# A change to a kernel

A Trainium2 kernel in raw Bass. Each change is traced through the code before it is run; then its result is given, and at the end why.

## The inputs

From the reference program:

~~~python
kernel_name = 'mk_adaln_attn_ffn_d1_seqx_r4_2ea6de'
~~~

The reference program's inputs, by name, type and shape:

~~~text
x: float32 [8, 256, 1024]
itok_B_0_23: int32 [8]
itok_B_3_7: int32 [8]
L0_cond_W: float32 [1024, 1024]
L0_cond_b: float32 [1024]
L0_cond_lora_As: float32 [32, 1024, 16]
L0_cond_lora_Bs: float32 [32, 16, 1024]
L0_attn_w_q: float32 [1024, 1024]
L0_attn_w_k: float32 [1024, 256]
L0_attn_w_v: float32 [1024, 256]
L0_attn_w_o: float32 [1024, 1024]
L0_cond2_weight: float32 [8, 1024, 1024]
L0_ffn_router_w: float32 [4, 1024]
L0_ffn_A: float32 [4, 16, 1024]
L0_ffn_B: float32 [4, 1024, 16]
~~~

## The kernel

This version passes the check below. Parts that the changes do not touch are left out, as marked.

~~~python
from contextlib import ExitStack
import numpy as np
import concourse.bass as bass
from concourse import mybir
P = 128
B, T, D = 8, 256, 1024
KT = D // P
H, G, HD = 32, 8, 32
HG = H // G
NKV = G * HD
NQKV = D + 2 * NKV
R = 16
LORA_SCALE = 2.0
E = 4
ER = E * R
EC = ER + E
FFN_SCALE = 4.0
T2 = 2 * T
PAIRS = B // 2
# ... lines 20 to 26 left out
BLOCKS = ["k0", "q0", "q1", "q2", "v0", "v1", "q3", "k1", "q4", "q5", "q6", "q7"]
NB = len(BLOCKS)
CHUNKS = 3
CB = NB // CHUNKS
# ... lines 31 to 33 left out
def f(ap):
    return ap.bitcast(F32)
# ... lines 36 to 39 left out
R1 = R0 + 32768
R2 = R1 + 22528
# ... lines 42 to 44 left out
    def at(name, shape, dt, offset):
        return nc.alloc_sbuf_tensor_at(name, shape, dt, offset=offset)
    return at
def fold_stage(nc, sem, at, ctx, wq, id_sb, idx_sb, ones, W, Wqkv, bias, lora_BT, ident, idx, idx2_sb, idx2,
               b_scratch, bb_scratch):
    st = Stage()
    w_hi, w_lo = at("w_hi", [P, KT, D], F32R, R0), at("w_lo", [P, KT, D], F32R, R1)
    w_raw = at("w_raw", [P, KT, D], F32, R1)
    q_hi, q_lo = at("q_hi", [P, KT, 512], F32R, R1 + 32768), at("q_lo", [P, KT, 512], F32R, R1 + 49152)
    q_raw = at("q_raw", [P, KT, 512], F32, R1 + 49152)
    bt_hi, bt_lo = at("bt_hi", [P, KT, B, R], F32R, R1 + 65536), at("bt_lo", [P, KT, B, R], F32R, R1 + 69632)
    bt_raw = at("bt_raw", [P, B, KT, R], F32, R1 + 73728)
    bp = at("bp", [P, 2, 512], F32R, R1 + 73728)
    acc = at("acc", [P, 512], F32, R1 + 77824)
    brow = at("brow", [2, 512], F32R, R1 + 77824)
# ... lines 60 to 63 left out
    q_landed = [sem(f"q_landed{k}") for k in range(KT)]
# ... lines 65 to 73 left out
    st.w_used, st.tile_done, st.id_landed, st.idx_landed = w_used, tile_done, id_landed, idx_landed
    st.b_used, st.bias_done, st.bp_stored, st.brow_stored = b_used, bias_done, bp_stored, brow_stored
    st.tile_lo, st.bp_done, st.brow_done, st.ones_set = tile_lo, bp_done, brow_done, ones_set
    def by_batch(ap):
        return ap.rearrange("p k b r -> p b k r")
    def bank(j, m):
        return (m + 2 * j) % 8
    def sync(sp, ahead):
        def load_q(j, k):
            sp.dma_start(q_raw[:, k], Wqkv[k * P:(k + 1) * P, j * 512:(j + 1) * 512]).then_inc(q_landed[k], 16)
# ... lines 84 to 92 left out
        for j in range(CHUNKS):
# ... lines 94 to 102 left out
            for part in range(2):
                sp.dma_start(b_scratch[part, :, cols], f(bp[:, part])).then_inc(bp_stored, 16)
            sp.wait_ge(brow_done, j + 1)
            sp.dma_start(bb_scratch[:, cols], f(brow[:])).then_inc(brow_stored, 16)
    def gpsimd(pool):
        pool.memset(ones[:], 1.0).then_inc(ones_set, 1)
        pool.wait_ge(idx_landed, 32)
        for b in range(B):
            slot = pool.value_load(idx_sb[0:1, b:b + 1], min_val=0, max_val=31)
            pool.dma_start(bt_raw[:, b], lora_BT[bass.ds(slot, 1)].rearrange("s p k r -> p (s k) r")
                           ).then_inc(bt_landed, 16)
    def scalar(act, ahead):
        def split_q(j, k):
            act.wait_ge(q_landed[k], 16 * (j + 1))
            nc.scalar.activation(q_hi[:, k], q_raw[:, k], ACT.Copy).then_inc(q_hi_done, 1)
        for k in range(KT):
            split_q(0, k)
            act.wait_ge(w_landed[k], 16)
            nc.scalar.activation(w_hi[:, k], w_raw[:, k], ACT.Copy).then_inc(w_hi_done, 1)
        act.wait_ge(bt_landed, 16 * B)
        nc.scalar.activation(by_batch(bt_hi[:]), bt_raw[:], ACT.Copy).then_inc(bt_hi_done, 1)
        for j in range(CHUNKS):
            if j == CHUNKS - 1:
                ahead(act, False)
            for m in range(KT):
                act.wait_ge(tile_done, KT * j + m + 1)
                nc.scalar.activation(wq[:, CB * j:CB * (j + 1), 0, m * P:(m + 1) * P],
                                     psF[:, bank(j, m)].rearrange("p (u c) -> p u c", u=CB),
                                     ACT.Copy).then_inc(tile_hi, 1)
# ... lines 132 to 139 left out
            nc.scalar.activation(bp[:, 0], psF[:, bank(j, 0)], ACT.Copy).then_inc(bp_hi_done, 1)
            act.wait_ge(bias_done, j + 1)
            nc.scalar.activation(brow[:], psF[0:2, bank(j, 1)], ACT.Copy).then_inc(brow_hi_done, 1)
    def vector(dve, ahead):
        def split_q(j, k):
            dve.wait_ge(q_hi_done, KT * j + k + 1)
            dve.tensor_tensor(q_lo[:, k], q_raw[:, k], f(q_hi[:, k]), ALU.subtract).then_inc(q_lo_done, 1)
        def accumulate(j):
# ... lines 148 to 151 left out
            for k in range(KT):
                dve.wait_ge(q_lo_done, KT * j + k + 1)
                for part, q in enumerate((q_hi, q_lo)):
                    n = 2 * (KT * j + k) + part
                    if k == 0 and part == 0:
# ... lines 157 to 161 left out
        for k in range(KT):
            split_q(0, k)
            dve.wait_ge(w_hi_done, k + 1)
            dve.tensor_tensor(w_lo[:, k], w_raw[:, k], f(w_hi[:, k]), ALU.subtract).then_inc(w_lo_done, 1)
        dve.wait_ge(bt_hi_done, 1)
        dve.tensor_tensor(by_batch(bt_lo[:]), bt_raw[:], by_batch(f(bt_hi[:])), ALU.subtract).then_inc(bt_lo_done, 1)
        dve.wait_ge(id_landed, 16)
        for j in range(CHUNKS):
# ... lines 170 to 172 left out
            for m in range(KT):
                dve.wait_ge(tile_hi, KT * j + m + 1)
                units, cols = slice(CB * j, CB * (j + 1)), slice(m * P, (m + 1) * P)
                dve.tensor_tensor(wq[:, units, 1, cols], psF[:, bank(j, m)].rearrange("p (u c) -> p u c", u=CB),
                                  f(wq[:, units, 0, cols]), ALU.subtract).then_inc(tile_lo, 1)
# ... lines 178 to 183 left out
            dve.tensor_tensor(bp[:, 1], psF[:, bank(j, 0)], f(bp[:, 0]), ALU.subtract).then_inc(bp_done, 1)
            dve.wait_ge(brow_hi_done, j + 1)
            dve.scalar_tensor_tensor(brow[:], f(brow[:]), id_sb[0:2, 1:2], psF[0:2, bank(j, 1)],
                                     ALU.mult, ALU.subtract).then_inc(brow_done, 1)
    def tensor(pe):
        def first_row_tile():
            for i, (w, q) in enumerate(((w_hi, q_hi), (w_hi, q_lo), (w_lo, q_hi))):
# ... lines 191 to 193 left out
                elif i == 1:
# ... lines 195 to 197 left out
                for m in range(KT):
                    pe.matmul(psF[:, bank(0, m)], w[:, 0, m * P:(m + 1) * P], q[:, 0], start=(i == 0), stop=False)
        for j in range(CHUNKS):
            for k in range(KT):
# ... lines 202 to 207 left out
                for m in range(KT):
                    if j and k == 0:
                        if m < 6:
                            pe.wait_ge(tile_lo, KT * (j - 1) + m + 3)
                        elif m == 6:
# ... lines 213 to 215 left out
                    for i, (w, q) in enumerate(((w_hi, q_hi), (w_hi, q_lo), (w_lo, q_hi))):
                        mm = pe.matmul(psF[:, bank(j, m)], w[:, k, m * P:(m + 1) * P], q[:, k],
# ... lines 218 to 225 left out
            for k in range(KT):
                for i, (b, q) in enumerate(((bt_hi, q_hi), (bt_hi, q_lo), (bt_lo, q_hi))):
                    mm = pe.matmul(psF[:, bank(j, 0)], b[:, k].rearrange("p b r -> p (b r)"), q[:, k],
# ... lines 229 to 234 left out
            pe.matmul(psF[0:2, bank(j, 1)], ones[:, 0:2], acc[:], start=True, stop=True).then_inc(bias_done, 1)
    st.sync, st.gpsimd, st.scalar, st.vector, st.tensor = sync, gpsimd, scalar, vector, tensor
    return st
WORK = [
    ([], ["q2:0-4"]),
    (["v0"], ["q2:4-8"]),
# ... lines 241 to 262 stand in the diff
def work(n, part):
    for w in FIRST.get(n, WORK[n % STEPS])[part] if n < N else []:
        p = n // STEPS + (w[0] == "+")
        u, _, ks = w.lstrip("+").partition(":")
        first, end = (int(v) for v in ks.split("-")) if ks else (0, KT)
        if p < PAIRS:
# ... lines 269 to 292 stand in the diff
    u_stack = at("u_stack", [98, T2], F32R, R1 + 14336)
    b_stack = at("b_stack", [98, NQKV], F32R, R1 + 16384)
    k_stack = at("k_stack", [98, 2, G, T], F32R, R2)
    q_stack = at("q_stack", [98, QS, 2, HG, T], F32R, R2 + 16384)
    probs = at("probs", [P, KK, HG * T], F32, R2 + 40960)
    v_sb = at("v_sb", [P, 2, KK, G, HD], F32, R2 + 49152)
    nmax_rows = at("nmax_rows", [16, 2, P], F32, R2 + 53248)
    o_sb = at("o_sb", [P, 2, T], F32, R2 + 54272)
    rden = at("rden", [P, T], F32, R2 + 56320)
    psP = ctx.enter_context(nc.psum_tensor("psP", [P, 2, 512], F32))
    psS = ctx.enter_context(nc.psum_tensor("psS", [P, 2, 512], F32))
    psT = ctx.enter_context(nc.psum_tensor("psT", [P, 2, 512], F32))
    psO = ctx.enter_context(nc.psum_tensor("psO", [P, 2, T], F32))
    psM = ctx.enter_context(nc.psum_tensor("psM", [P, 512], F32))
    x_landed = [sem(f"x_landed{k}") for k in range(KT)]
    x_hi_done, x_lo_done, x_used = sem("x_hi_done"), sem("x_lo_done"), sem("x_used")
    a_landed, a_hi_done, a_lo_done = sem("a_landed"), sem("a_hi_done"), sem("a_lo_done")
# ... lines 310 to 318 stand in the diff
    rows_landed = [sem(f"rows_landed{i}") for i in range(2)]
    st_done, exp_done = sem("st_done"), sem("exp_done")
    sum_done, pv_done, rden_done, o_copied = sem("sum_done"), sem("pv_done"), sem("rden_done"), sem("o_copied")
    o_stored = [sem(f"o_stored{i}") for i in range(2)]
    st.proj_done, st.proj_act, st.proj_dve, st.s_max = proj_done, proj_act, proj_dve, s_max
# ... lines 324 to 329 stand in the diff
    def bank(p, u):
        return unit(p, u) % 2
    def load_x(sp, p, k):
        if p:
            sp.wait_ge(x_used, KT * (p - 1) + k + 1)
        elif k < KT - 1:
            sp.wait_ge(before.w_used, k + 1)
        else:
            sp.wait_ge(before.tile_done, CHUNKS * KT)
        sp.dma_start(both(x_raw[:, k, 1]), xT[2 * p:2 * p + 2, :, k].rearrange("b p t -> p b t")).then_inc(x_landed[k], 16)
    def split_x_hi(act, p, k):
        act.wait_ge(x_landed[k], 16 * (p + 1))
        nc.scalar.activation(x[:, k, 0], x_raw[:, k, 1], ACT.Copy).then_inc(x_hi_done, 1)
    def split_x_lo(dve, p, k):
        dve.wait_ge(x_hi_done, KT * p + k + 1)
        dve.tensor_tensor(x[:, k, 1], x_raw[:, k, 1], f(x[:, k, 0]), ALU.subtract).then_inc(x_lo_done, 1)
    def split_a_hi(act, p):
        act.wait_ge(a_landed, 32 * (p + 1))
        if p == 0:
            act.wait_ge(filled, 1)
        for c in range(2):
            ins = nc.scalar.activation(a_stack[:, c, :, c * R:(c + 1) * R], a_raw[:, c], ACT.Copy)
        ins.then_inc(a_hi_done, 1)
    def split_a_lo(dve, p):
        dve.wait_ge(a_hi_done, p + 1)
        for c in range(2):
            ins = dve.tensor_tensor(a_stack[:, c, :, (2 + c) * R:(3 + c) * R], a_raw[:, c],
                                    f(a_stack[:, c, :, c * R:(c + 1) * R]), ALU.subtract)
        ins.then_inc(a_lo_done, 1)
# ... lines 359 to 366 left out
    def ahead_vector(dve, last):
        for k in [KT - 1] if last else range(KT - 1):
            split_x_lo(dve, 0, k)
        if not last:
            split_a_lo(dve, 0)
    def sync(sp):
        def load_b(p):
            if p:
                sp.wait_ge(proj_done, unit(p, "u"))
# ... lines 376 to 391 stand in the diff
            if 1 <= n <= N:
                _, _, c, slot = where(n - 1)
                sp.wait_ge(rows_done, n)
# ... lines 395 to 419 stand in the diff
        def load_a(p):
            for c in range(2):
                slot = pool.value_load(idx_sb[0:1, 2 * p + c:2 * p + c + 1], min_val=0, max_val=31)
                pool.dma_start(a_raw[:, c], lora_A[bass.ds(slot, 1)].rearrange("s p k r -> p (s k) r")
                               ).then_inc(a_landed, 16)
        pool.wait_ge(before.w_used, 6)
# ... lines 426 to 430 left out
        pool.wait_ge(before.bias_done, CHUNKS)
        pool.memset(f(k_stack[96:98]), 1.0).then_inc(filled, 1)
        for n in range(N):
            p, s = n // STEPS, n % STEPS
            if s == 2 and p + 1 < PAIRS:
                pool.wait_ge(u_lo_done, p + 1)
                load_a(p + 1)
            for hp in range(2):
                pool.wait_ge(exp_done, TILES * n + 2 * hp + 2)
                if n and hp == 0:
# ... lines 441 to 446 stand in the diff
            act.wait_ge(proj_done, unit(p, "u") + 1)
            nc.scalar.activation(u_t[:], psP[32:64, bank(p, "u")], ACT.Copy).then_inc(proj_act, 1)
            act.wait_ge(proj_dve, dve_unit(p, "u") + 1)
# ... lines 450 to 471 stand in the diff
            if p:
                act.wait_ge(pv_done, STEPS * p + c - 1)
            nc.scalar.activation(v_sb[:, c, t % 2], psP[:, bank(p, f"v{t}"), 0:NKV].rearrange("p (g d) -> p g d", g=G),
                                 ACT.Copy).then_inc(proj_act, 1)
# ... lines 476 to 483 stand in the diff
                act.wait_ge(pv_done, n)
            nc.scalar.activation(probs[:, i % 2, (i // 2) * 512:(i // 2 + 1) * 512], psT[:, i % 2],
                                 ACT.Exp, scale=ATT_SCALE).then_inc(exp_done, 1)
        def step(n):
            p, s = n // STEPS, n % STEPS
            more = n < N and p + 1 < PAIRS
# ... lines 490 to 507 stand in the diff
                exp(n - 2, 2)
# ... lines 509 to 518 stand in the diff
        act.wait_ge(filled, 3)
        for u in ("u", "k0", "q0"):
            evacuate(0, u)
# ... lines 522 to 548 stand in the diff
            dve.tensor_reduce(nmax[:, n % 2, 2 * hp:2 * hp + 2, qt], psS[:, i % 2].rearrange("p (h k) -> p h k", h=2),
                              AX.X, ALU.max, negate=True).then_inc(s_max, 1)
        def split_maxima(n):
            flat = nmax[:, n % 2].rearrange("p h q -> p (h q)")
            dve.wait_ge(s_max, TILES * (n + 1))
            dve.tensor_copy(nmax_parts[:, n % 2, 0:8], flat).then_inc(nmax_hi, 1)
            dve.wait_ge(nmax_hi, n + 1)
            dve.tensor_tensor(nmax_parts[:, n % 2, 8:16], flat, f(nmax_parts[:, n % 2, 0:8]),
                              ALU.subtract).then_inc(nmax_lo, 1)
# ... lines 558 to 561 left out
                dve.wait_ge(o_stored[n % 2], 16 * (n // 2))
            dve.wait_ge(rden_done, n + 1)
            dve.tensor_tensor(o_sb[:, n % 2], psO[:, 0], rden[:], ALU.mult).then_inc(o_copied, 1)
        def step(n):
            p, s = n // STEPS, n % STEPS
            more = n < N and p + 1 < PAIRS
# ... lines 568 to 577 stand in the diff
            if n < N:
# ... lines 579 to 594 stand in the diff
        dve.wait_ge(filled, 3)
        for u in ("u", "k0", "q0"):
            evacuate(0, u)
        for n in range(N + 3):
            step(n)
    def tensor(pe):
        def free(p, u):
            i = unit(p, u) - 2
            if i >= 0:
                pe.wait_ge(proj_act, i + 1)
                q, v = i // NS, SEQ[i % NS]
                if v in SEQ_DVE:
                    pe.wait_ge(proj_dve, dve_unit(q, v) + 1)
            else:
                pe.wait_ge(before.tile_lo, CHUNKS * KT)
        def project_u(p):
            free(p, "u")
            pe.wait_ge(a_lo_done, p + 1)
            out = psP[0:64, bank(p, "u")]
            for c in range(2):
                cols = slice(c * T, (c + 1) * T)
                for k in range(KT):
                    if c == 0:
                        pe.wait_ge(x_lo_done, KT * p + k + 1)
                    if k == 0:
                        pe.matmul(out[:, cols], a_stack[:, c, k], x[:, k, 0, cols], start=True, stop=False)
                    pe.matmul(out[0:32, cols], a_stack[:, c, k, 0:32], x[:, k, 1, cols], start=False, stop=False,
                              skip_group_check=True)
                    if k:
                        mm = pe.matmul(out[:, cols], a_stack[:, c, k], x[:, k, 0, cols], start=False,
                                       stop=(k == KT - 1))
            mm.then_inc(proj_done, 1)
        def low_rank_ready(p):
# ... lines 628 to 630 left out
        def project(p, u, first, end):
            if first == 0:
                free(p, u)
            i = BLOCKS.index(u)
            out = psP[:, bank(p, u)]
            for k in range(first, end):
                for n_, (w, part) in enumerate(((0, 0), (0, 1), (1, 0))):
                    mm = pe.matmul(out, wq[:, i, w, k * P:(k + 1) * P], x[:, k, part],
                                   start=(k == 0 and n_ == 0), stop=False)
                if u == "q7":
                    mm.then_inc(x_used, 1)
            if end == KT:
                if u == "k0":
                    low_rank_ready(p)
                pe.matmul(out, b_stack[:, i * P:(i + 1) * P], u_stack[:], start=False, stop=True).then_inc(proj_done, 1)
        def project_v(p, t):
            free(p, f"v{t}")
            i = BLOCKS.index("v0")
            out, toks = psP[:, bank(p, f"v{t}"), 0:NKV], slice(t * P, (t + 1) * P)
            for k in range(KT):
                for n_, (w, part) in enumerate(((0, 0), (0, 1), (1, 0))):
                    pe.matmul(out, x[:, k, part, toks], wq[:, i:i + 2, w, k * P:(k + 1) * P],
                              start=(k == 0 and n_ == 0), stop=False)
            pe.matmul(out, u_stack[:, toks], b_stack[:, i * P:(i + 2) * P], start=False, stop=True).then_inc(proj_done, 1)
        def run_work(n, part):
            for p, u, first, end in work(n, part):
                if u == "u":
                    project_u(p)
                elif u[0] == "v":
                    project_v(p, int(u[1]))
                else:
                    project(p, u, first, end)
            ahead.tensor(pe, n, part)
        def scores(n, i):
            p, g, c, slot = where(n)
            hp, qt = i // 2, i % 2
# ... lines 667 to 676 stand in the diff
                mm = pe.matmul(psS[:, i % 2, j * T:(j + 1) * T], q_stack[0:96, slot, c, 2 * hp + j, qt * P:(qt + 1) * P],
                               k_stack[0:96, c, g], start=True, stop=True)
            mm.then_inc(s_done, 1)
        def scores_t(n, i):
            p, g, c, slot = where(n)
            hp, kt = i // 2, i % 2
            if i == 0:
                pe.wait_ge(rows_landed[n % 2], 32 * (n // 2 + 1))
            if n or i >= 2:
                pe.wait_ge(exp_done, TILES * n + i - 1)
            pe.matmul(psT[:, kt], k_stack[0:98, c, g, kt * P:(kt + 1) * P],
                      q_stack[0:98, slot, c, 2 * hp:2 * hp + 2].rearrange("p h t -> p (h t)"),
                      start=True, stop=True).then_inc(st_done, 1)
        def outputs(n):
            p, g, c, _ = where(n)
            pe.wait_ge(exp_done, TILES * (n + 1))
            if n:
                pe.wait_ge(o_copied, n)
            if g == 0:
                pe.wait_ge(proj_act, unit(p, f"v{2 * c + 1}") + 1)
            for kt in range(KK):
                for h in range(HG):
                    pe.matmul(psO[HD * h:HD * h + HD, 0], v_sb[:, c, kt, g], probs[:, kt, h * T:(h + 1) * T],
                              start=(kt == 0), stop=(kt == KK - 1))
            pe.wait_ge(sum_done, 2 * (n + 1))
            for h in range(HG):
# ... lines 703 to 724 left out
            run_work(n, 1)
            if 2 <= n <= N + 1:
                scores_t(n - 2, 2)
                scores_t(n - 2, 3)
        project_u(0)
        project(0, "k0", 0, KT)
# ... lines 731 to 736 stand in the diff
def finish_stage(nc, sem, at, ctx, wq, id_sb, idx_sb, before, ahead, xT, oT, Wo, cond2, RA, ffn_B, outT):
    RAW, SPLIT = 4, 2
    ROWS_AT = [[0], [1], [2], [3], [4], [5], [6, 7], []]
# ... lines 740 to 751 stand in the diff
    ra_raw = at("ra_raw", [P, KT, EC], F32, R0)
    ra_hi, ra_lo = at("ra_hi", [P, KT, EC], F32R, R0 + 2176), at("ra_lo", [P, KT, EC], F32R, R0 + 4352)
    x_sb = at("x_sb", [P, 2, KT, T], F32, R0 + 8192)
    cond_raw, cond_lo = at("cond_raw", [P, RAW, D], F32, R1 + 4096), at("cond_lo", [P, RAW, D], F32R, R1 + 4096)
    cond_hi = at("cond_hi", [P, SPLIT, D], F32R, R0 + 24576)
    g_sb = at("g_sb", [EC, D], F32, R2 + 32768)
# ... lines 758 to 761 left out
    shift, gate, losses = (at(name, [P, 2, E], F32, R2 + 51040 + 32 * i) for i, name in enumerate(("shift", "gate", "losses")))
    top, gsum = (at(name, [P, 2], F32, R2 + 51136 + 32 * i) for i, name in enumerate(("top", "gsum")))
# ... lines 764 to 790 left out
    def o_part(c, part):
        return wq[:, 8 + 2 * c + part].rearrange("p w (k t) -> p (w k) t", t=T)
# ... lines 793 to 796 left out
            sp.wait_ge(wo_done, KT * (n - 1))
        sp.dma_start(o_land(n % 2), oT[n]).then_inc(o_landed[n % 2], 16)
    def load_x(sp, n):
        sp.dma_start(x_sb[:, n % 2], xT[n]).then_inc(x_landed[n % 2], 16)
    def ahead_sync(sp, n):
        s = n - LAST
# ... lines 803 to 814 stand in the diff
        if s == 13:
            load_x(sp, 1)
            load_o(sp, 1)
    def sync(sp):
        def store(n):
            for j in range(YT):
                sp.wait_ge(y_added, YT * n + j + 1)
                sp.dma_start(outT[n, :, 2 * j:2 * j + 2], x_sb[:, n % 2, 2 * j:2 * j + 2]).then_inc(stored, 16)
        sp.wait_ge(before.pv_done, N)
        sp.wait_ge(before.o_copied, N)
        for half in range(2):
            sp.dma_start(fb_raw[ER * half:ER * (half + 1)], ffn_B).then_inc(fb_landed, 16)
        for s in before.o_stored:
# ... lines 828 to 838 left out
    def load_cond(pool, n, ks):
        slot = pool.value_load(idx_sb[0:1, n:n + 1], min_val=0, max_val=7)
        for k in ks:
            if KT * n + k >= RAW:
                pool.wait_ge(cond_used, KT * n + k - RAW + 1)
            pool.dma_start(cond_raw[:, k % RAW], cond2[bass.ds(slot, 1), k].rearrange("s p d -> (s p) d")
# ... lines 845 to 848 left out
    def scale_hi(act, n):
        act.wait_ge(o_landed[n % 2], 16 * (n // 2 + 1))
        nc.scalar.activation(o_part(n % 2, 0), o_land(n % 2), ACT.Copy).then_inc(o_hi_done, 1)
    def scale_lo(dve, n):
        dve.wait_ge(o_hi_done, n + 1)
        dve.tensor_tensor(o_part(n % 2, 1), o_land(n % 2), f(o_part(n % 2, 0)), ALU.subtract).then_inc(o_lo_done, 1)
# ... lines 855 to 860 left out
    def w_o_tile(pe, n, m, ks):
        out = psW[:, m % 2, 0:T]
        if ks[0] == 0:
            if n == 0 and m < 2:
                pe.wait_ge(wo_lo_done, KT)
                pe.wait_ge(o_lo_done, 1)
                pe.wait_ge(before.proj_act, PAIRS * NS)
                pe.wait_ge(before.proj_dve, PAIRS * ND)
            else:
                pe.wait_ge(x2_done, KT * n + m - 1)
        for k in ks:
            for i, (w, o) in enumerate(((0, 0), (0, 1), (1, 0))):
# ... lines 873 to 876 left out
    def cond_row_hi(act, r):
# ... lines 878 to 880 left out
        nc.scalar.activation(cond_hi[:, r % SPLIT], cond_raw[:, r % RAW], ACT.Copy).then_inc(cond_hi_done, 1)
    def cond_row_lo(dve, r):
        dve.wait_ge(cond_hi_done, r + 1)
        dve.tensor_tensor(cond_lo[:, r % RAW], cond_raw[:, r % RAW], f(cond_hi[:, r % SPLIT]),
                          ALU.subtract).then_inc(cond_lo_done, 1)
    def cond_row(pe, n, k):
        r = KT * n + k
        pe.wait_ge(cond_lo_done, r + 1)
        if k == 0:
            if n == 0:
                pe.wait_ge(ra_lo_done, 1)
                pe.wait_ge(before.s_max, 4 * N)
            else:
                pe.wait_ge(g_copied, n)
        for i, (a, w) in enumerate(((ra_hi, cond_hi[:, r % SPLIT]), (ra_hi, cond_lo[:, r % RAW]),
                                    (ra_lo, cond_hi[:, r % SPLIT]))):
            for half in range(2):
                mm = pe.matmul(psG[0:EC, half], a[:, k], w[:, half * 512:(half + 1) * 512],
                               start=(k == 0 and i == 0), stop=(k == KT - 1 and i == 2))
        mm.then_inc(cond_used, 1)
    def ahead_scalar(act, n):
        s = n - LAST
        if s in WO_SPLIT:
# ... lines 904 to 910 stand in the diff
            nc.scalar.activation(ra_hi[:], ra_raw[:], ACT.Copy).then_inc(ra_hi_done, 1)
        for r in ROWS_SPLIT.get(s, ()):
# ... lines 913 to 919 stand in the diff
            residual(dve, 0, m)
        if part == 1 and s == 14:
            dve.wait_ge(ra_hi_done, 1)
            dve.tensor_tensor(ra_lo[:], ra_raw[:], f(ra_hi[:]), ALU.subtract).then_inc(ra_lo_done, 1)
        if part == 1:
            for r in ROWS_SPLIT.get(s, ()):
                cond_row_lo(dve, r)
    def ahead_gpsimd(pool, n):
        s = n - LAST
        if s in WO_SPLIT:
            k = WO_SPLIT[s]
# ... lines 931 to 937 stand in the diff
        if m is not None:
            w_o_tile(pe, 0, m, range(KT))
        k = ROWS_MULT.get((n - LAST, part))
        if k is not None:
            cond_row(pe, 0, k)
    def scalar(act):
# ... lines 944 to 948 left out
        def gated_part(n):
            act.wait_ge(gated_turned, n)
            nc.scalar.activation(gated_hi[:], psX[:, 1, 0:T], ACT.Copy, scale=FFN_SCALE).then_inc(gated_hi_done, 1)
        def batch(n):
            if n:
                gates(n)
# ... lines 955 to 961 stand in the diff
            if n == 0:
                act.wait_ge(fb_landed, 32)
                nc.scalar.activation(fb_stack[:], fb_raw[:], ACT.Copy).then_inc(fb_hi_done, 1)
            act.wait_ge(cond_used, KT * (n + 1))
            nc.scalar.activation(g_sb[:], psG[0:EC].rearrange("p a b -> p (a b)"), ACT.Copy).then_inc(g_copied, 1)
            if n + 1 < B:
                cond_row(KT * (n + 1))
                cond_row(KT * (n + 1) + 1)
        act.wait_ge(before.pv_done, N)
        act.wait_ge(before.o_copied, N)
# ... lines 972 to 975 left out
    def vector(dve):
        def cond_row(r):
            cond_row_lo(dve, r)
        def gates(n):
            done = [0]
            def step(ins):
                done[0] += 1
                ins.then_inc(chain, 1)
# ... lines 984 to 990 left out
            dve.tensor_tensor(shift[:], logit, wide(top[:]), ALU.subtract).then_inc(shifted, 1)
            for i in range(E - 1):
                ins = dve.tensor_tensor(beats[:, :, i], logit[:, :, i:i + 1].to_broadcast([P, 2, E]), logit, ALU.is_ge)
            step(ins)
# ... lines 995 to 997 left out
            step(dve.tensor_tensor(losses[:, :, 0:E - 1], losses[:, :, 0:E - 1], wins[:], ALU.subtract))
# ... lines 999 to 1004 left out
            for t in range(2):
                for copy in range(2):
                    ins = dve.tensor_tensor(gated[:, t, copy * ER:(copy + 1) * ER].rearrange("p (e r) -> p e r", e=E),
# ... lines 1008 to 1010 left out
            ins.then_inc(gated_done, 1)
        def gated_part(n):
            dve.wait_ge(gated_hi_done, n)
            dve.scalar_tensor_tensor(gated_lo[:], psX[:, 1, 0:T], FFN_SCALE, f(gated_hi[:]),
                                     ALU.mult, ALU.subtract).then_inc(gated_lo_done, 1)
# ... lines 1016 to 1023 left out
            dve.tensor_tensor(x_sb[:, c, 2 * j:2 * j + 2], x_sb[:, c, 2 * j:2 * j + 2],
                              psY[:, j % 2].rearrange("p (m t) -> p m t", m=2), ALU.add).then_inc(y_added, 1)
        def batch(n):
            if n:
                gates(n)
            for m in range(KT):
                if m == 7 and n:
# ... lines 1031 to 1037 stand in the diff
                if n == 0:
                    if m == 1:
                        for e in range(E):
                            ins = dve.memset(chosen[:, e:e + 1], e - 1.5)
                        for i in range(E - 1):
                            dve.memset(later[:, i, 0:i + 1], 0.0)
                            ins = dve.memset(later[:, i, i + 1:E], 1.0)
                        ins.then_inc(chain, 1)
# ... lines 1046 to 1053 left out
                if m == 6 and n == 0:
                    dve.wait_ge(fb_hi_done, 1)
                    dve.tensor_tensor(fb_stack[ER:P], fb_raw[ER:P], f(fb_stack[ER:P]),
                                      ALU.subtract).then_inc(fb_lo_done, 1)
# ... lines 1058 to 1066 left out
    def tensor(pe):
        def turn_g(n):
            if n == 0:
                pe.wait_ge(before.o_copied, N)
# ... lines 1071 to 1091 left out
        def y_tile(n, j):
            if j == 0:
                pe.wait_ge(gated_lo_done, n)
                if n == 1:
                    pe.wait_ge(fb_lo_done, 1)
            if j >= 2 or n > 1:
                pe.wait_ge(y_added, YT * (n - 1) + j - 1)
            for m in (2 * j, 2 * j + 1):
                for i, g in enumerate((gated_hi, gated_lo)):
                    mm = pe.matmul(psY[:, j % 2, (m % 2) * T:(m % 2 + 1) * T], fb_stack[:, m * P:(m + 1) * P], g[:],
# ... lines 1102 to 1108 stand in the diff
            turn_g(0)
            middle(0)
        def batch(n):
            pe.wait_ge(o_lo_done, n + 1)
            for m in range(KT):
                if m == 7:
# ... lines 1115 to 1117 left out
                elif n > 1 or m:
# ... lines 1119 to 1135 left out
    st.sync, st.gpsimd, st.scalar, st.vector, st.tensor = sync, gpsimd, scalar, vector, tensor
    return st
_INS = ["xT", "itok_A", "itok_C", "W", "bias", "lora_A", "lora_BT", "Wqkv", "Wo", "cond2", "RA", "ffn_B", "ident"]
def build(nc, a, outT):
    oT = nc.dram_tensor("o_scratch", (B, P, G, T), F32).ap()
    b_scratch = nc.dram_tensor("b_scratch", (2, P, NQKV), F32).ap()
    bb_scratch = nc.dram_tensor("bb_scratch", (2, NQKV), F32).ap()
    with ExitStack() as outer:
        def sem(name):
            return outer.enter_context(nc.semaphore(name))
        at = placer(nc)
# ... lines 1147 to 1150 left out
        nmax = at("nmax", [P, 2, HG, 2], F32, SMALL + 736)
        nmax_parts = at("nmax_parts", [P, 2, 2 * HG * 2], F32R, SMALL + 800)
# ... lines 1153 to 1188 left out
def kernel(x, itok_B_0_23, itok_B_3_7, L0_cond_W, L0_cond_b, L0_cond_lora_As, L0_cond_lora_Bs, L0_attn_w_q,
# ... lines 1190 to 1213 left out
    aps, sent = {}, {}
    for name in _INS:
        v = np.ascontiguousarray(arrays[name])
        sent[f"in_{name}"] = v
        aps[name] = nc.dram_tensor(f"in_{name}", v.shape, mybir.dt.from_np(v.dtype), kind="ExternalInput").ap()
    outT = nc.dram_tensor("outT", (B, P, KT, T), F32, kind="ExternalOutput").ap()
    build(nc, aps, outT)
    r = _run(nc, [sent], core_ids=[0])
    out = r.results[0]["outT"]
    return np.ascontiguousarray(out.transpose(0, 3, 2, 1).reshape(B, T, D))
~~~

## The check

Each version is built for the chip and then run in the instruction-level simulator with its race detector on. The run must end, and the outputs must be finite and agree with the reference within bounds. A version can fail by a data race, a semaphore race, a deadlock, NaN or inf, wrong values, a read of memory that it has not written, or a refusal by the build. The simulator fills memory that was never written with NaN and refuses most reads of bytes that still belong to an earlier tile.

## Change 1, to the kernel above

~~~diff
--- before.py
+++ after.py
@@ -241,22 +241,23 @@
     (["v1"], ["v2"]),
     (["v3"], ["q3:0-4"]),
     (["q3:4-8"], ["k1:0-4"]),
-    (["k1:4-8"], ["q4:0-2"]),
-    (["q4:2-5"], ["q4:5-8"]),
-    (["q5:0-4"], ["q5:4-5"]),
-    (["q5:5-8"], ["q6:0-2"]),
-    (["q6:2-4"], ["q6:4-6"]),
-    (["q6:6-8"], ["q7:0-3"]),
+    (["k1:4-8"], ["q4:0-3"]),
+    (["q4:3-6"], ["q4:6-8", "q5:0-1"]),
+    (["q5:1-4"], ["q5:4-6"]),
+    (["q5:6-8", "q6:0-1"], ["q6:1-4"]),
+    (["q6:4-8"], ["q7:0-3"]),
     (["q7:3-6"], ["q7:6-8"]),
     ([], ["+u"]),
-    (["+k0:0-4"], ["+k0:4-8"]),
-    (["+q0:0-4"], ["+q0:4-8"]),
-    (["+q1:0-4"], ["+q1:4-8"]),
+    (["+k0:0-3"], ["+k0:3-6"]),
+    (["+k0:6-8", "+q0:0-2"], ["+q0:2-5"]),
+    (["+q0:5-8", "+q1:0-1"], ["+q1:1-4"]),
+    (["+q1:4-6"], ["+q1:6-8"]),
 ]
 FIRST = {0: (["q1"], ["v0"]), 1: (["q2:0-4"], ["q2:4-8"])}
 SEQ = ["u", "k0", "q0", "q1", "v0", "q2", "v1", "v2", "v3", "q3", "k1", "q4", "q5", "q6", "q7"]
 NS = len(SEQ)
 SEQ_DVE = [u for u in SEQ if u[0] != "v"]
+SEQ_QK = SEQ_DVE[1:]
 ND = len(SEQ_DVE)
 STEPS = 2 * G
 N = PAIRS * STEPS
@@ -269,24 +270,35 @@
             yield p, u, first, end
 def finished(n, part):
     return [(p, u) for p, u, _, end in work(n, part) if end == KT]
-def evacuated(n, part):
-    units = [(p, u) for p, u in finished(n, part) if u != "q7"]
-    if part == 0 and n:
-        units += [(p, u) for p, u in finished(n - 1, 1) if u == "q7"]
-    return units
 def unit(p, u):
     return NS * p + SEQ.index(u)
 def dve_unit(p, u):
     return ND * p + SEQ_DVE.index(u)
+QS = 3
+COPIES = 3 * HG
+def query_slot(p, g):
+    return (G * p + g) % QS
+def slot_read(p, g):
+    return 2 * (G * p + g - QS) + 1
+def sent(n, part):
+    units = []
+    for m in range(max(n - 2, 0), n + 1):
+        for q in range(2):
+            for p, u in finished(m, q):
+                if u[0] in "qk":
+                    w = slot_read(p, int(u[1:])) + 2 if u[0] == "q" else 0
+                    if (n, part) == max((m, q), (w, 1)) if w > 0 else (n, part) == (m, q):
+                        units.append((p, u))
+    return units
 def attend_stage(nc, sem, at, ctx, wq, id_sb, idx_sb, ones, nmax, nmax_parts, before, ahead, xT, lora_A, b_scratch,
                  bb_scratch, oT):
     KK = 2
     TILES = 4
-    QS = 3
     st = Stage()
     x = at("x_hl", [P, KT, 2, T2], F32R, R0)
     x_raw = at("x_raw", [P, KT, 2, T2], F32, R0)
     p_sum = at("p_sum", [P, HG * T], F32, R1)
+    stage_hi, stage_lo = at("stage_hi", [P, T2], F32R, R1 + 4096), at("stage_lo", [P, T2], F32R, R1 + 6144)
     a_stack = at("a_stack", [P, 2, KT, 4 * R], F32R, R1 + 8192)
     u_t = at("u_t", [32, T2], F32, R1 + 12288)
     a_raw = at("a_raw", [P, 2, KT, R], F32, R1 + 12288)
@@ -310,9 +322,8 @@
     filled, b_landed = sem("filled"), sem("b_landed")
     u_hi_done, u_dup_done, u_lo_done = sem("u_hi_done"), sem("u_dup_done"), sem("u_lo_done")
     proj_done, proj_act, proj_dve = sem("proj_done"), sem("proj_act"), sem("proj_dve")
-    half_hi = sem("half_hi")
-    k_dup = [sem(f"k_dup{j}") for j in range(2)]
-    q_dup = [sem(f"q_dup{j}") for j in range(QS)]
+    k_landed = [sem(f"k_landed{j}") for j in range(2)]
+    q_landed = [sem(f"q_landed_{j}") for j in range(QS)]
     s_done, s_max = sem("s_done"), sem("s_max")
     nmax_hi, nmax_lo = sem("nmax_hi"), sem("nmax_lo")
     turned, rows_done = sem("turned"), sem("rows_done")
@@ -324,6 +335,16 @@
     st.exp_done, st.pv_done, st.o_copied, st.o_stored = exp_done, pv_done, o_copied, o_stored
     def both(ap):
         return ap.rearrange("p (b t) -> p b t", b=2)
+    def wait_landed(eng, p, u):
+        j = int(u[1:])
+        if u[0] == "q":
+            eng.wait_ge(q_landed[query_slot(p, j)], 16 * COPIES * ((G * p + j) // QS + 1))
+        else:
+            eng.wait_ge(k_landed[j], 16 * COPIES * (p + 1))
+    def wait_stage(eng, p, u):
+        i = SEQ_QK.index(u)
+        if p or i:
+            wait_landed(eng, p if i else p - 1, SEQ_QK[i - 1])
     def where(n):
         s = n % STEPS
         return n // STEPS, s // 2, s % 2, (n // 2) % QS
@@ -376,16 +397,26 @@
             for part, row in ((0, 0), (1, 32), (0, 64)):
                 sp.dma_start(f(b_stack[row:row + 32]), b_scratch[part, 32 * p:32 * p + 32]).then_inc(b_landed, 16)
             sp.dma_start(f(b_stack[96:98]), bb_scratch).then_inc(b_landed, 16)
-        def double(p, u):
-            j = int(u[1:] or 0)
-            if u[0] in "qk":
-                sp.wait_ge(proj_act, unit(p, u) + 1)
+        def send(p, u):
+            j = int(u[1:])
             if u[0] == "q":
-                slot = (G * p + j) % QS
-                sp.dma_start(f(q_stack[64:96, slot]), f(q_stack[0:32, slot])).then_inc(q_dup[slot], 16)
-            elif u[0] == "k":
-                sp.dma_start(f(k_stack[32:64, :, 4 * j:4 * j + 4]),
-                             f(k_stack[0:32, :, 4 * j:4 * j + 4])).then_inc(k_dup[j], 16)
+                slot = query_slot(p, j)
+                if slot_read(p, j) >= 0:
+                    sp.wait_ge(st_done, TILES * (slot_read(p, j) + 1))
+                rows, landed = (0, 64, 32), q_landed[slot]
+            else:
+                if p:
+                    sp.wait_ge(st_done, TILES * (STEPS * (p - 1) + 8 * (j + 1)))
+                rows, landed = (0, 32, 64), k_landed[j]
+            for i, row in enumerate(rows):
+                if i == 0:
+                    sp.wait_ge(proj_act, unit(p, u) + 1)
+                if i == 2:
+                    sp.wait_ge(proj_dve, dve_unit(p, u) + 1)
+                for h in range(HG):
+                    to = q_stack[row:row + 32, slot, :, h] if u[0] == "q" else k_stack[row:row + 32, :, 4 * j + h]
+                    stage = stage_lo if i == 2 else stage_hi
+                    sp.dma_start(f(to), f(both(stage[32 * h:32 * h + 32]))).then_inc(landed, 16)
         def step(n):
             p, s = n // STEPS, n % STEPS
             more = n < N and p + 1 < PAIRS
@@ -395,25 +426,25 @@
                 for part in range(2):
                     sp.dma_start(f(q_stack[96 + part:97 + part, slot, c].rearrange("p h t -> p (h t)")),
                                  nmax_rows[8 * part:8 * part + 8, (n - 1) % 2]).then_inc(rows_landed[(n - 1) % 2], 16)
-            for unit_ in evacuated(n, 0):
-                double(*unit_)
+            for unit_ in sent(n, 0):
+                send(*unit_)
             if n >= 3:
                 po, go, co, _ = where(n - 3)
                 sp.wait_ge(o_copied, n - 2)
                 sp.dma_start(oT[2 * po + co, :, go], o_sb[:, (n - 3) % 2]).then_inc(o_stored[(n - 3) % 2], 16)
             if more:
-                for k in {10: range(0, 3), 11: range(3, KT)}.get(s, ()):
+                for k in {9: range(0, 3), 10: range(3, KT)}.get(s, ()):
                     load_x(sp, p + 1, k)
-            for unit_ in evacuated(n, 1):
-                double(*unit_)
-            if more and s == 12:
+            for unit_ in sent(n, 1):
+                send(*unit_)
+            if more and s == 11:
                 load_b(p + 1)
             ahead.sync(sp, n)
         sp.wait_ge(before.bp_stored, 32 * CHUNKS)
         sp.wait_ge(before.brow_stored, 16 * CHUNKS)
         load_b(0)
         for u in ("k0", "q0"):
-            double(0, u)
+            send(0, u)
         for n in range(N + 3):
             step(n)
     def gpsimd(pool):
@@ -441,6 +472,9 @@
                     pool.wait_ge(pv_done, n)
                 heads = slice(hp * T2, (hp + 1) * T2)
                 pool.tensor_tensor(p_sum[:, heads], probs[:, 0, heads], probs[:, 1, heads], ALU.add).then_inc(sum_done, 1)
+            if (n + 2) % STEPS == 10 and p + 1 < PAIRS:
+                for k in range(3):
+                    split_x_lo(pool, p + 1, k)
             ahead.gpsimd(pool, n + 2)
     def scalar(act):
         def copy_u(p):
@@ -450,22 +484,10 @@
             nc.scalar.activation(u_stack[0:32], u_t[:], ACT.Copy, scale=LORA_SCALE).then_inc(u_hi_done, 1)
             act.wait_ge(u_hi_done, p + 1)
             nc.scalar.activation(u_stack[32:64], f(u_stack[0:32]), ACT.Copy).then_inc(u_dup_done, 1)
-        def copy_heads(p, u, to):
+        def copy_stage(p, u):
             act.wait_ge(proj_done, unit(p, u) + 1)
-            for h in range(HG):
-                ins = nc.scalar.activation(to(h), both(psP[32 * h:32 * h + 32, bank(p, u)]), ACT.Copy)
-                if h == 1:
-                    ins.then_inc(half_hi, 1)
-            ins.then_inc(proj_act, 1)
-        def copy_k(p, j):
-            if p:
-                act.wait_ge(st_done, TILES * (STEPS * (p - 1) + 8 * (j + 1)))
-            copy_heads(p, f"k{j}", lambda i: k_stack[0:32, :, 4 * j + i])
-        def copy_q(p, g):
-            slot, read_by = (G * p + g) % QS, 2 * (G * p + g - QS) + 1
-            if read_by >= 0:
-                act.wait_ge(st_done, TILES * (read_by + 1))
-            copy_heads(p, f"q{g}", lambda h: q_stack[0:32, slot, :, h])
+            wait_stage(act, p, u)
+            nc.scalar.activation(stage_hi[:], psP[:, bank(p, u)], ACT.Copy).then_inc(proj_act, 1)
         def copy_v(p, t):
             c = t // 2
             act.wait_ge(proj_done, unit(p, f"v{t}") + 1)
@@ -476,8 +498,10 @@
         def evacuate(p, u):
             if u == "u":
                 copy_u(p)
+            elif u[0] == "v":
+                copy_v(p, int(u[1]))
             else:
-                {"k": copy_k, "q": copy_q, "v": copy_v}[u[0]](p, int(u[1]))
+                copy_stage(p, u)
         def exp(n, i):
             act.wait_ge(st_done, TILES * n + i + 1)
             if i == 0 and n:
@@ -490,18 +514,18 @@
             if 1 <= n <= N:
                 act.wait_ge(turned, n)
                 nc.scalar.activation(nmax_rows[:, (n - 1) % 2], psM[0:16, 0:P], ACT.Copy).then_inc(rows_done, 1)
-            if more and s == 12:
+            if more and s == 11:
                 for k in (6, 7):
                     split_x_hi(act, p + 1, k)
             if 2 <= n <= N + 1:
                 exp(n - 2, 0)
                 exp(n - 2, 1)
-            if more and s == 11:
+            if more and s == 10:
                 for k in range(3):
                     split_x_hi(act, p + 1, k)
-            for unit_ in evacuated(n, 0):
+            for unit_ in finished(n, 0):
                 evacuate(*unit_)
-            for unit_ in evacuated(n, 1):
+            for unit_ in finished(n, 1):
                 if unit_[1][0] == "v":
                     evacuate(*unit_)
             if 2 <= n <= N + 1:
@@ -509,10 +533,10 @@
                 exp(n - 2, 3)
             if more and s == 8:
                 split_a_hi(act, p + 1)
-            if more and s == 11:
+            if more and s == 10:
                 for k in range(3, 6):
                     split_x_hi(act, p + 1, k)
-            for unit_ in evacuated(n, 1):
+            for unit_ in finished(n, 1):
                 if unit_[1][0] != "v":
                     evacuate(*unit_)
             ahead.scalar(act, n)
@@ -522,27 +546,16 @@
         for n in range(N + 3):
             step(n)
     def vector(dve):
-        def lows(p, u, to, hi):
-            for h in range(HG):
-                if h == 0:
-                    dve.wait_ge(half_hi, 10 * p + [v for v in SEQ if v[0] in "qk"].index(u) + 1)
-                if h == 2:
-                    dve.wait_ge(proj_act, unit(p, u) + 1)
-                ins = dve.tensor_tensor(to(h), both(psP[32 * h:32 * h + 32, bank(p, u)]), f(hi(h)), ALU.subtract)
-            ins.then_inc(proj_dve, 1)
         def evacuate(p, u):
-            j = int(u[1:] or 0)
             if u == "u":
                 dve.wait_ge(proj_act, unit(p, "u") + 1)
                 dve.tensor_tensor(u_t[:], psP[0:32, bank(p, "u")], u_t[:], ALU.add).then_inc(proj_dve, 1)
                 dve.wait_ge(u_hi_done, p + 1)
                 dve.scalar_tensor_tensor(u_stack[64:96], u_t[:], LORA_SCALE, f(u_stack[0:32]),
                                          ALU.mult, ALU.subtract).then_inc(u_lo_done, 1)
-            elif u[0] == "k":
-                lows(p, u, lambda i: k_stack[64:96, :, 4 * j + i], lambda i: k_stack[0:32, :, 4 * j + i])
-            elif u[0] == "q":
-                slot = (G * p + j) % QS
-                lows(p, u, lambda h: q_stack[32:64, slot, :, h], lambda h: q_stack[0:32, slot, :, h])
+            elif u[0] in "qk":
+                dve.wait_ge(proj_act, unit(p, u) + 1)
+                dve.tensor_tensor(stage_lo[:], psP[:, bank(p, u)], f(stage_hi[:]), ALU.subtract).then_inc(proj_dve, 1)
         def maxima(n, i):
             hp, qt = i // 2, i % 2
             dve.wait_ge(s_done, TILES * n + i + 1)
@@ -568,10 +581,10 @@
             if n < N:
                 maxima(n, 0)
                 maxima(n, 1)
-            if more and s == 12:
+            if more and s == 11:
                 for k in range(3, KT):
                     split_x_lo(dve, p + 1, k)
-            for unit_ in evacuated(n - 1, 1) if n else []:
+            for unit_ in finished(n - 1, 1) if n else []:
                 if unit_[1] != "u":
                     evacuate(*unit_)
             ahead.vector(dve, n, 0)
@@ -579,16 +592,13 @@
                 maxima(n, 2)
                 maxima(n, 3)
                 split_maxima(n)
+            for unit_ in finished(n, 0):
+                evacuate(*unit_)
             if n >= 3:
                 normalise(n - 3)
             if more and s == 8:
                 split_a_lo(dve, p + 1)
-            if more and s == 11:
-                for k in range(3):
-                    split_x_lo(dve, p + 1, k)
-            for unit_ in evacuated(n, 0):
-                evacuate(*unit_)
-            for unit_ in evacuated(n, 1):
+            for unit_ in finished(n, 1):
                 if unit_[1] == "u":
                     evacuate(*unit_)
             ahead.vector(dve, n, 1)
@@ -667,10 +677,9 @@
             if i == 0:
                 if n == 0:
                     pe.wait_ge(filled, 3)
-                pe.wait_ge(proj_dve, dve_unit(p, f"q{g}") + 1)
-                pe.wait_ge(q_dup[slot], 16 * ((G * p + g) // QS + 1))
+                wait_landed(pe, p, f"q{g}")
                 if g % 4 == 0:
-                    pe.wait_ge(k_dup[g // 4], 16 * (p + 1))
+                    wait_landed(pe, p, f"k{g // 4}")
             if n or i >= 2:
                 pe.wait_ge(s_max, TILES * n + i - 1)
             for j in range(2):
@@ -731,6 +740,7 @@
         project(0, "q0", 0, KT)
         for n in range(N + 3):
             step(n)
+    st.wait_landed = wait_landed
     st.ahead_sync, st.ahead_scalar, st.ahead_vector = ahead_sync, ahead_scalar, ahead_vector
     st.sync, st.gpsimd, st.scalar, st.vector, st.tensor = sync, gpsimd, scalar, vector, tensor
     return st
@@ -740,12 +750,12 @@
     YT = KT // 2
     CH = 11
     LAST = N - STEPS
-    ROWS_SPLIT = {15: [0, 1], 16: [2], 17: [3, 4], 18: [5]}
-    ROWS_MULT = {(16, 1): 0, (17, 0): 1, (17, 1): 2, (18, 0): 3, (18, 1): 4}
-    WO_LOAD = {2: [0], 3: [1], 4: [2], 5: [3, 4], 6: [5], 7: [6], 8: [7]}
+    ROWS_SPLIT = {15: [0, 1], 16: [2, 3], 17: [4, 5], 18: [6]}
+    ROWS_MULT = {(16 + k // 2, k % 2): k for k in range(6)}
+    WO_LOAD = {2: [0], 3: [1, 2], 4: [3, 4], 5: [5], 6: [6], 7: [7]}
     WO_FREE = ["q1", "q1", "q1", "q2", "v3", "v3", "q3", "k1"]
-    WO_SPLIT = {4 + k: k for k in range(KT)}
-    FIRST_TILES = {(13 + m // 2, m % 2): m for m in range(KT)}
+    WO_SPLIT = {3 + k: k for k in range(KT)}
+    FIRST_TILES = {(12 + m // 2, m % 2): m for m in range(KT)}
     st = Stage()
     wo_raw = at("wo_raw", [P, KT, 2, D], F32, WQ)
     o_raw = at("o_raw", [P, 2, 2, KT, T], F32, WQ + KT * 2 * D * 4)
@@ -803,12 +813,12 @@
         for k in WO_LOAD.get(s, ()):
             sp.wait_ge(before.proj_done, unit(PAIRS - 1, WO_FREE[k]) + 1)
             sp.dma_start(wo_raw[:, k, 1], Wo[k * P:(k + 1) * P]).then_inc(wo_landed[k], 16)
-        if s == 9:
+        if s == 8:
             sp.wait_ge(before.proj_done, unit(PAIRS - 1, "q5") + 1)
             for i in range(2):
                 sp.wait_ge(before.o_stored[i], 16 * G)
             load_o(sp, 0)
-        if s == 12:
+        if s == 11:
             sp.wait_ge(before.proj_done, PAIRS * NS)
             load_x(sp, 0)
             sp.dma_start(ra_raw[:], RA).then_inc(const_landed, 16)
@@ -904,7 +914,7 @@
             k = WO_SPLIT[s]
             act.wait_ge(wo_landed[k], 16)
             nc.scalar.activation(wq[:, k, 0], wo_raw[:, k, 1], ACT.Copy).then_inc(wo_hi_done, 1)
-        if s == 11:
+        if s == 10:
             scale_hi(act, 0)
         if s == 14:
             act.wait_ge(const_landed, 16)
@@ -913,7 +923,7 @@
             cond_row_hi(act, r)
     def ahead_vector(dve, n, part):
         s = n - LAST
-        if part == 1 and s == 12:
+        if part == 1 and s == 10:
             scale_lo(dve, 0)
         m = FIRST_TILES.get((s, 0) if part else (s - 1, 1))
         if m is not None:
@@ -931,7 +941,7 @@
             pool.wait_ge(wo_hi_done, k + 1)
             pool.tensor_tensor(wq[:, k, 1], wo_raw[:, k, 1], f(wq[:, k, 0]), ALU.subtract).then_inc(wo_lo_done, 1)
         if s == 13:
-            pool.wait_ge(before.proj_done, PAIRS * NS)
+            before.wait_landed(pool, PAIRS - 1, "q7")
             load_cond(pool, 0, range(RAW))
     def ahead_tensor(pe, n, part):
         m = FIRST_TILES.get((n - LAST, part))
@@ -955,7 +965,7 @@
                 cond_row(KT * n + 2)
                 cond_row(KT * n + 3)
                 gated_part(n)
-            for k in (4, 5, 6, 7) if n else (6, 7):
+            for k in (4, 5, 6, 7) if n else (7,):
                 cond_row(KT * n + k)
             if n + 1 < B:
                 scale_hi(act, n + 1)
@@ -1031,7 +1041,7 @@
                     turn_copies(n)
                 if n:
                     residual(dve, n, m)
-                if m < 6 and (n or m >= 4):
+                if m < 6 and (n or m >= 5):
                     cond_row(KT * n + m + 2)
                 if m == 7 and n == 0:
                     turn_copies(n)
@@ -1102,7 +1112,7 @@
                                    start=(i == 0), stop=(i == 1))
             mm.then_inc(y_done, 1)
         def first():
-            for k in (5, 6, 7):
+            for k in (6, 7):
                 cond_row(pe, 0, k)
             pe.wait_ge(o_lo_done, 2)
             w_o_tile(pe, 1, 0, range(KT))
~~~

### Trace

1. Hunks in order.
 - WORK: new k ranges for q4 to q6 and the next pair's k0, q0, q1; adds `SEQ_QK`.
 - Helpers: `evacuated` removed; `query_slot`, `slot_read`, `sent` added; `stage_hi`, `stage_lo` at R1+4096 and R1+6144.
 - Semaphores: `half_hi`, `k_dup`, `q_dup` give way to `k_landed`, `q_landed`; `wait_landed` and `wait_stage` added.
 - sync: `send` issues 12 DMAs per unit from the stage buffers; x and b loads come one step earlier.
 - gpsimd: `split_x_lo(pool, p + 1, k)` for k 0 to 2.
 - scalar: `copy_stage` writes `stage_hi`; splits of x move to steps 10 and 11.
 - vector: one subtract into `stage_lo`; k 0 to 2 of the x low part removed, k 3 to 7 moved to step 11.
 - tensor: `scores` waits through `wait_landed`.
 - finish stage: Wo, o, x and cond schedules shifted; pool waits on q7's landing.

2. WORK. The new list has 16 entries, equal to STEPS. Finish points: q3 (4,0), k1 (5,0), q4 (6,1), q5 (8,0), q6 (9,0), q7 (10,1), +u (11,1), +k0 (13,0), +q0 (14,0), +q1 (15,1). Every k range is covered once: q5 by 0-1, 1-4, 4-6, 6-8; q6 by 0-1, 1-4, 4-8. Evacuation order matches SEQ.

3. Space for the stage. `p_sum` is 4 x 256 x 4 = 4096 bytes, ending at R1+4096. `stage_hi` is 512 x 4 = 2048 bytes, to R1+6144; `stage_lo` ends at R1+8192, where `a_stack` starts. No overlap.

4. Row layout. Before, k held hi, hi, lo in rows 0, 32, 64 and q held hi, lo, hi. Now k uses `(0, 32, 64)` and q `(0, 64, 32)`, with the third copy from `stage_lo`. Same content. Source and target are both [32, 2, T].

5. Can the stage be overwritten while a DMA reads it? `copy_stage` calls `wait_stage`, which waits for all 12 x 16 increments of the previous unit. Its low copies wait for `proj_dve`, so the VectorE read of `stage_hi` is covered too. The same chain prevents two units in flight on one landing semaphore: q0 and q3 share slot 0 with values 192 and 384, and q3 is staged only after q2 landed, which came after q0 landed. Closed by `wait_stage`.

6. Can the delayed sends deadlock? `slot_read(0, 6)` is 7, so q6, finished at (9,0), goes out at (9,1), waiting `st_done` 32, met by scores_t(7,3) in tensor step 9. q7 has w = 11 and is sent at (11,1), waiting `st_done` 40, met after `project_u` in step 11. That unit's `free` needs q6 evacuated, and q6 was evacuated in step 9. +k0 waits for q7's landing in step 13. +q2 has w = 17 and finishes at (17,1). The range `max(n - 2, 0)` reaches every delayed unit. No cycle shows.

7. Stack reuse. q4 overwrites slot 1 after scores_t(3); k0 of pair 1 waits `st_done` 32, and k1 waits 64. These cover the last readers of each half.

8. Loads of x for pair 1. Sync step 9 loads k 0 to 2; `x_used` reaches 3 after q7:0-3 at (9,1). Step 10 loads k 3 to 7, released by q7:3-6 and q7:6-8. Scalar step 10 splits high parts 0 to 5, and step 11 splits 6 and 7. The high increments come from one in-order engine, so `x_hi_done` counts k correctly.

9. The low parts now have two producers. Pool at n = 8, after its sums, runs `split_x_lo(pool, p + 1, k)` for k 0, 1, 2. VectorE at step 11 runs `for k in range(3, KT)`. Both end in `.then_inc(x_lo_done, 1)`. Operands are SBUF only, so GpSimd may run the subtract. The question is whether anything puts pool's three increments before VectorE's five.

10. VectorE's own wait for k = 3 is `dve.wait_ge(x_hi_done, KT * p + k + 1)`, with p = 1 giving 12. Scalar meets it in step 10. It says nothing about pool. Before it, VectorE ran `maxima(11, 0)` and `maxima(11, 1)`, which need `s_done` from the scores of 11. A dependency through pool would have to come from `sum_done`. The sums of n = 8 precede pool's split, so `sum_done` 18 does not cover it; the next sum, n = 9, does.

11. Does VectorE at step 11 depend on the sums of 9? `outputs(9)` needs `exp_done` 40, whose last exponential is in scalar step 11, after `exp(9,0)`. `exp(9,0)` itself waits only for `pv_done` 9, hence `outputs(8)`, hence `sum_done` 18. The tensor step body is partly left out, but `outputs(9)` must follow scores_t(9,3), issued at the end of tensor step 11 after `run_work(11, 1)`. The scores feeding `maxima(11, 1)` wait on `s_max`, at most value 44. In VectorE, `normalise(8)` comes after the splits. So no printed wait carries pool's completion to VectorE's k = 3.

12. The consumer is `project_u(1)` at (11,1): `pe.wait_ge(x_lo_done, KT * p + k + 1)`, values 9 to 16. Pair 0 left the count at 8, all from VectorE. If pool lags, VectorE's k = 3 increment makes the count 9, and TensorE takes it as k = 0 and reads `x[:, 0, 1, cols]` while pool may still be writing. Values 9 to 15 can each be met by increments of either engine; only 16 is unambiguous. The Trainium skill says the engines run independently and synchronise only through semaphores, so queue positions on pool and VectorE give no order between them. This is a semaphore race and potentially a data race on the x low part.

13. Pair 0 is not affected: `ahead_vector` and the initial path split it on VectorE. The first exposure is at n = 8 to 11, for pair 1, and it recurs for pairs 2 and 3.

14. Finish stage. The k = 7 load of Wo waits for k1, finished at step 5. `load_o` at s = 8 waits for q5, finished at (8,0). `load_x` at s = 11 waits for all projections, the last at (10,1). First tiles start at s = 12; Wo low parts end at s = 10. Rows 0 to 5 are multiplied at steps 16 to 18, row 6 is split at 18, and `first` handles 6 and 7; scalar keeps `(7,)` and VectorE `m >= 5`, row 7. Consistent. `cond_raw` overlays the stage, and `wait_landed(pool, PAIRS - 1, "q7")` closes that.

15. Weighing. The staging, slots, layout and finish schedule close. What remains is `x_lo_done`, incremented by GpSimd and VectorE with no order and read at intermediate values. Numerically the run may come out right, because pool normally starts a step earlier, but the race detector judges order, not luck. The fault is met at the first pair change, as an ambiguous semaphore wait; a data race on `x[:, 0, 1]` is the alternative report.

Verdict before the run: it fails with a semaphore race (chance of passing: 10 in 100).

### Result

The version failed with a semaphore race.

~~~text
SemaphoreRace: DVE (I-4202) increments semaphore 149:x_lo_done from 11 to 12 and is not ordered after PE (I-7432)'s wait for it >= 9, which can be met by Pool (I-1529) (incremented it to 9) and also by this update: on hardware the wait may pass after either.
~~~

## Trying a fix

Step 12 found this: Pool's increment to 9 meets PE's wait, while DVE's k = 3 update from 11 to 12 has no order against it. DVE must wait for Pool's third increment, 11 for pair 1, before its first; Pool keeps k 0 to 2.

~~~diff
--- before.py
+++ after.py
@@ -583,4 +583,5 @@
                 maxima(n, 1)
             if more and s == 11:
+                dve.wait_ge(x_lo_done, KT * (p + 1) + 3)
                 for k in range(3, KT):
                     split_x_lo(dve, p + 1, k)
~~~

The waits reach 11, 19 and 27, so VectorE's increments follow the counted Pool increments; the next pair's Pool increments follow through x_used. The new risk is deadlock. Pool's splits need the sums of n = 8 and ScalarE's step 10, which as printed need nothing from VectorE after this wait in step 11. No semaphore or space is added. A second fault in the new landing counts or schedules, hidden so far, is the larger remaining risk. Chance of passing: 82 in 100.

The patched version passed the check.

The pass confirms that the wait removes the reported race and brings in no deadlock; the patched version was not run on a chip. It cures the fault: in each pair after the first, VectorE's five increments now come after Pool's three. VectorE's splits, and what follows them in its queue, now wait for Pool's three splits. The order of events that the try credits to step 12, with DVE's update from 11 to 12, is the message's; step 12 described the mirror case, in which VectorE's k = 3 increment itself makes the count 9. A Pool counter of its own for k 0 to 2, with PE waiting on both, should mend it too.

## Why change 1 failed

An increment that a wait for at least a count did not count is safe when it is ordered after the wait, or after the increments that the wait counted. It races when it is ordered after neither and can meet the wait in place of a counted one.

In the kernel before the change, the printed lines increment `x_lo_done` from VectorE alone, so program order on one engine gave the second kind of order. The change gives the first three increments of each later pair to Pool, and nothing orders VectorE's increments after those or after PE's wait.

A chip could be harmed (not run). The Trainium skill's overview says engines synchronise only through semaphores. `x` and `x_raw` share R0, so an early matmul would take unsplit input as the low part.

The trace in hindsight. Steps 9, 10 and 12 decided it: two producers, no order from Pool to VectorE, and PE's wait at an intermediate count.

Step 11 is false in "`exp(9,0)` itself waits only for `pv_done` 9": `exp` first waits `act.wait_ge(st_done, TILES * n + i + 1)`, here 37. That wait brings in nothing of Pool later than earlier sums, and not its splits for pair 1, so the finding stands. Step 11 also worked around a partly left-out tensor step.

The first result settles the doubt of steps 10 and 11: the detector found no order that makes VectorE's k = 3 increment safe. The possible data race on `x[:, 0, 1]` in steps 12 and 15 has the same cause. The patched version does not have it, since Pool's own increments must come before VectorE can add to the count.

To carry over. When a change moves part of a loop to another engine but keeps its completion semaphore, check every intermediate value a consumer waits for: could the other engine's increments reach it first? Then check whether anything orders those increments after the wait, or after the increments that the wait counts.
